# Two-layer graph network: edge messages, neighbour sums, node updates

A Trainium2 kernel in raw Bass, and a series of changes to it. Each change is traced through the code, then its result is given.

The kernel runs node and edge phases over 50000 nodes and 50000 edges, with one program per engine and, inside a block, semaphores as the only order between engines. In layer 1 the near programs treat 98 groups of four 128-edge tiles: the tensor engine finds window rows and turns gathered rows into `bank[s % 2]`, runs a two-stage MLP through `bank[2]` and `bank[3]`, sums messages per node in banks 4 and 5 and transposes the sums into banks 6 and 7, and the vector engine adds the sums into `c["agg"]`. `rounds_of_blocks` software-pipelines each engine: at step t every listed part runs for group t + offset, in list order, with its own offset. `count(s, k, back, ESLOTS)` is the group number plus one minus `back`, so a wait on it names the group whose instruction must have finished. Most near buffers have two slots chosen by `s % 2`, and each producer waits, itself or through earlier waits, for the last reader before it rewrites a slot.

## The inputs

The reference program's inputs, by name, type and shape:

~~~text
x: float32 [50000, 64]
src: int32 [50000]
dst: int32 [50000]
edge_weight: float32 [50000]
edge_weight_n2: float32 [50000]
L0_gnn_W: float32 [64, 64]
L0_gnn_b: float32 [64]
L0_gnn_deg_coeff: float32 [2]
L0_gnn_coeff_param: float32 [3]
L0_gnn_scale_param: float32 [1]
L1_gnn_mW1: float32 [128, 128]
L1_gnn_mb1: float32 [128]
L1_gnn_mW2: float32 [128, 64]
L1_gnn_mb2: float32 [64]
L1_gnn_uW1: float32 [128, 128]
L1_gnn_ub1: float32 [128]
L1_gnn_uW2: float32 [128, 64]
L1_gnn_ub2: float32 [64]
~~~

## The kernel

This version passes the check below. Parts that the changes do not touch are left out, as marked.

~~~python
import concourse.bass as bass
from concourse import mybir
from contextlib import ExitStack
FP32 = mybir.dt.float32
INT32 = mybir.dt.int32
BF16 = mybir.dt.bfloat16
FP16 = mybir.dt.float16
ALU = mybir.AluOpType
ACT = mybir.ActivationFunctionType
AX = mybir.AxisListType
P = 128
N = 50000
E = 50000
D = 64
DH = 128
R = 8
BLOCK = P * R
BLOCKS = -(-N // BLOCK)
LAST_BASE = N - BLOCK
SLOTS = 8
ROUNDS = BLOCKS // SLOTS
G = 4
ESLOTS = 4
TILES = 392
GROUPS = TILES // G
WK = 3
WINDOW = P * WK
NB = 392
AB = 4
SPAN = AB * P
LAST_AT = NB - AB
CLIP = 2000.0
CLAMPED = "prepare clamps it on the chip"
TRASH = N + P
ROWS = TRASH + G * P
SPARE = G + 1
CHUNKS = -(-TILES // P)
FULL = CHUNKS - 1
LAST_T = TILES - FULL * P
REST = E - FULL * P * P
REST_T, REST_E = REST // P, REST % P
EPS_LN = 1e-5
EPS_SIM = 1e-8
assert BLOCKS % SLOTS == 1 and SLOTS % 2 == 0 and GROUPS % 2 == 0 and TILES * P >= E and REST_E > 0
class Steps:
    def __init__(self, eng, sem, start=0):
        self.eng, self.sem, self.n, self.made = eng, sem, start, 0
    def mark(self, ins):
        self.n = self.n + 1
        self.made += 1
        ins.then_inc(self.sem, 1)
    def wait(self):
        self.eng.wait_ge(self.sem, self.n)
    def link(self, ins):
        self.mark(ins)
        self.wait()
class Semaphores:
    def __init__(self, nc):
        self.nc, self.ctx, self.made = nc, ExitStack(), []
    def new(self, name):
        self.made.append(self.ctx.enter_context(self.nc.semaphore(name)))
        return self.made[-1]
# ... lines 63 to 65 left out
            def _(sp):
                for sem in self.made:
                    sp.sem_clear(sem)
        self.ctx.close()
        self.ctx, self.made = ExitStack(), []
def began(k):
    return not isinstance(k, int) or k > 0
def count(s, k, back=0, slots=0):
    return (slots or SLOTS) * k + s + 1 - back
def has(s, k, back, slots=0):
    return not isinstance(k, int) or count(s, k, back, slots) > 0
def rows_of(tab, base, r=R):
    return tab[bass.ds(base, P * r), :].rearrange("(p r) d -> p (r d)", r=r)
def build(nc, x, src, dst, edge_weight, edge_weight_n2, W, b, deg_coeff, coeff_param, scale_param,
          mW1, mb1, mW2, mb2, uW1, ub1, uW2, ub2, out):
    ctx = ExitStack()
    with ctx:
        def sb(name, shape, dt=FP32):
            return ctx.enter_context(nc.sbuf_tensor(name, shape, dt))
        def table(name, shape):
            return nc.dram_tensor(name, shape, FP32, kind="Internal").ap()
        tabs = {name: table(name, [ROWS, D]) for name in ("wh", "x1", "h1", "agg")}
        tabs["ends"] = table("ends", [2, TILES, P])
        tabs["rel"] = nc.dram_tensor("rel", [TILES, P], FP16, kind="Internal").ap()
        c = dict(
            sems=Semaphores(nc),
            gathered=[[ctx.enter_context(nc.semaphore(f"e{layer}_gathered{s}")) for s in range(ESLOTS)]
                      for layer in range(2)],
            added=[[ctx.enter_context(nc.semaphore(f"e{layer}_added{s}")) for s in range(ESLOTS)]
# ... lines 95 to 117 left out
            bank=[ctx.enter_context(nc.psum_tensor(f"bank{i}", [P, 512], FP32)) for i in range(8)],
# ... lines 119 to 129 left out
def prepare(nc, c, tabs, src, dst, edge_weight, edge_weight_n2, W, b, deg_coeff, coeff_param,
            scale_param, mW1, mb1, mW2, mb2, uW1, ub1, uW2, ub2):
    with ExitStack() as ctx:
        def sb(name, shape, dt=FP32):
            return ctx.enter_context(nc.sbuf_tensor(name, shape, dt))
        def sem(name):
            return c["sems"].new(name)
# ... lines 137 to 150 left out
        TC = GROUPS * G
# ... lines 152 to 169 left out
        with nc.Block() as block:
# ... lines 171 to 196 left out
            def _(act):
# ... lines 198 to 219 left out
                act.wait_ge(soft_exp, 1)
                nc.scalar.activation(soft[2][:], soft[1][:], ACT.Ln, bias=1.0).then_inc(soft_log, 1)
                act.wait_ge(mlps_loaded, 10 * 16)
            @block.gpsimd
# ... lines 224 to 251 left out
            def _(pe):
# ... lines 253 to 268 left out
                nc.tensor.matmul(c["bank"][5][0:1, 0:CHUNKS], ones_col[:], short[:], start=True,
                                 stop=True).then_inc(first_done, 1)
                pe.wait_ge(first_row_ready, 1)
                nc.tensor.matmul(c["bank"][6][:, 0:TC], c["ones_row"][:], first_row[:], start=True,
                                 stop=True).then_inc(first_spread, 1)
                pe.wait_ge(rel_ready, 1)
                for ch in range(CHUNKS):
# ... lines 276 to 280 left out
            def _(dve):
# ... lines 282 to 346 left out
                steps.link(nc.vector.tensor_scalar(c["mix"][:], cps[2][:], soft[1][:, TC:TC + 1], None, ALU.mult))
def rounds_of_blocks(eng, parts, slots=0, blocks=0):
    slots, blocks = slots or SLOTS, blocks or BLOCKS
    full = blocks // slots
    lag = -min(offset for offset, _ in parts)
    first = 1 + max(1, -(-lag // slots))
    def steps(k):
        for j in range(slots):
            for offset, part in parts:
                s, r = (j + offset) % slots, k + (j + offset) // slots
                if not isinstance(k, int) or 0 <= r * slots + s < blocks:
                    part(s, r)
    for k in range(first):
        steps(k)
    with eng.Fori(first, full) as k:
        steps(k)
    for k in range(full, full + first + 1):
        steps(k)
def base_of(s, k):
    if isinstance(k, int) and k * SLOTS + s == BLOCKS - 1:
        return LAST_BASE
    return (k * SLOTS + s) * BLOCK
def rows(a):
    return a.rearrange("p (r d) -> p r d", d=D)
def by_row(a):
    return a.unsqueeze(2).to_broadcast([P, R, D])
class Slots:
    def __init__(self, nc, c, ctx, tag):
        self.nc, self.ctx, self.tag, self.all = nc, ctx, tag, c["sems"]
    def bufs(self, name, shape, n=SLOTS, dt=FP32):
        return [self.ctx.enter_context(self.nc.sbuf_tensor(f"{self.tag}_{name}{s}", shape, dt)) for s in range(n)]
    def sem(self, name):
        return self.all.new(f"{self.tag}_{name}")
    def sems(self, name, n=SLOTS):
        return [self.sem(f"{name}{s}") for s in range(n)]
class LayerNorm:
    def __init__(self, nc, c, slots, h):
        self.nc, self.c, self.h = nc, c, h
        self.x, self.xc, self.sq = (slots.bufs(n, [P, R * D]) for n in ("x", "xc", "sq"))
        self.total, self.mean, self.ssq, self.std, self.rstd = (
            slots.bufs(n, [P, R]) for n in ("total", "mean", "ssq", "std", "rstd"))
        self.x_in = slots.sems("x_in")
        (self.total_ready, self.mean_ready, self.xc_ready, self.sq_ready, self.ssq_ready,
         self.std_ready, self.rstd_ready, self.h_ready) = (
            slots.sem(n) for n in ("total_ready", "mean_ready", "xc_ready", "sq_ready", "ssq_ready",
                                    "std_ready", "rstd_ready", "h_ready"))
    def dve_total(self, dve, s, k):
        dve.wait_ge(self.x_in[s], 16 * (k + 1))
        self.nc.vector.tensor_reduce(self.total[s][:], rows(self.x[s][:]), AX.X,
                                     ALU.add).then_inc(self.total_ready, 1)
    def dve_mean(self, dve, s, k):
        dve.wait_ge(self.total_ready, count(s, k))
        self.nc.vector.tensor_scalar(self.mean[s][:], self.total[s][:], 1.0 / D, None,
                                     ALU.mult).then_inc(self.mean_ready, 1)
# ... lines 401 to 406 left out
    def act_square(self, act, s, k):
        act.wait_ge(self.xc_ready, count(s, k))
        if began(k):
            act.wait_ge(self.ssq_ready, count(s, k, SLOTS))
        self.nc.scalar.activation(self.sq[s][:], self.xc[s][:], ACT.Square).then_inc(self.sq_ready, 1)
    def dve_squares(self, dve, s, k):
        dve.wait_ge(self.sq_ready, count(s, k))
        self.nc.vector.tensor_reduce(self.ssq[s][:], rows(self.sq[s][:]), AX.X,
                                     ALU.add).then_inc(self.ssq_ready, 1)
    def act_std(self, act, s, k):
        act.wait_ge(self.ssq_ready, count(s, k))
        self.nc.scalar.activation(self.std[s][:], self.ssq[s][:], ACT.Sqrt, bias=self.c["eps_ln"][:, 0:1],
                                  scale=1.0 / D).then_inc(self.std_ready, 1)
    def dve_rstd(self, dve, s, k):
        dve.wait_ge(self.std_ready, count(s, k))
        self.nc.vector.reciprocal(self.rstd[s][:], self.std[s][:]).then_inc(self.rstd_ready, 1)
    def dve_h(self, dve, s, k):
        dve.wait_ge(self.rstd_ready, count(s, k))
        self.nc.vector.scalar_tensor_tensor(self.h[s], rows(self.xc[s][:]), 0.0, by_row(self.rstd[s][:]),
                                            ALU.max, ALU.mult).then_inc(self.h_ready, 1)
def node_phase0(nc, c, tabs, x):
    with ExitStack() as ctx:
# ... lines 429 to 449 left out
            def load(s, k):
                if began(k):
                    sp.wait_ge(x1_ready, count(s, k, SLOTS))
                sp.dma_start(ln.x[s][:], rows_of(x, base_of(s, k))).then_inc(ln.x_in[s], 16)
# ... lines 454 to 459 left out
            def mean(s, k):
                ln.dve_total(dve, s, k)
                ln.dve_mean(dve, s, k)
            def squares(s, k):
                ln.dve_squares(dve, s, k)
            def normed(s, k):
                if began(k):
                    dve.wait_ge(turned, count(s, k, SLOTS))
                ln.dve_rstd(dve, s, k)
                ln.dve_h(dve, s, k)
            rounds_of_blocks(dve, [(-2, squares), (0, mean), (-2, normed)])
        @block.gpsimd
        def _(pool):
            def begin_x1(s, k):
                pool.wait_ge(wh_ready, count(s, k))
                pool.wait_ge(x1_part, count(s, k))
                if began(k):
                    pool.wait_ge(stored[s], 32 * k)
                nc.gpsimd.tensor_tensor(x1[s][:], part[s][:], ln.x[s][:], ALU.add).then_inc(x1_ready, 1)
            rounds_of_blocks(pool, [(-1, lambda s, k: ln.pool_centre(pool, s, k)), (-6, begin_x1)])
        @block.scalar
        def _(act):
            def copy_hT(s, k):
                act.wait_ge(turned, count(s, k))
                if began(k):
                    act.wait_ge(wh_done, count(s, k, SLOTS))
                nc.scalar.copy(hT[s][:], turn_bank[s % 2][:]).then_inc(hT_ready, 1)
            def copy_wh(s, k):
                act.wait_ge(wh_done, count(s, k))
                if began(k):
                    act.wait_ge(stored[s], 32 * k)
                nc.scalar.copy(wh[s][:], wh_bank[s % 2][:]).then_inc(wh_ready, 1)
                if began(k):
                    act.wait_ge(x1_ready, count(s, k, SLOTS))
# ... lines 494 to 497 left out
        def _(pe):
            def turn(s, k):
                pe.wait_ge(ln.h_ready, count(s, k))
                if has(s, k, 2):
# ... lines 502 to 533 left out
            def load(s, k):
                if began(k):
                    sp.wait_ge(ln.xc_ready, count(s, k, SLOTS))
                sp.dma_start(ln.x[s][:], rows_of(tabs["x1"], base_of(s, k))).then_inc(ln.x_in[s], 16)
# ... lines 538 to 542 left out
            def normed(s, k):
                if began(k):
                    dve.wait_ge(stored[s], 16 * k)
                ln.dve_h(dve, s, k)
# ... lines 547 to 550 left out
        def _(pool):
            nc.gpsimd.memset(c["agg"][:], 0.0).then_inc(agg_clear, 1)
            rounds_of_blocks(pool, [(0, lambda s, k: ln.pool_centre(pool, s, k))])
            pool.wait_ge(agg_clear, 1)
        @block.scalar
        def _(act):
            rounds_of_blocks(act, [(-2, lambda s, k: ln.act_std(act, s, k)), (0, lambda s, k: ln.act_square(act, s, k))])
# ... lines 558 to 568 left out
def edge_programs(nc, block, c, tabs, near, far, layer):
# ... lines 570 to 576 left out
    def _(sp):
        def apart():
            edge_loads(nc, sp, c, tabs, far, layer, False)
            if layer == 1:
                for s in range(ESLOTS):
                    sp.wait_ge(far.added[s], 16 * G * -(-(GROUPS - s) // ESLOTS))
                sp.dma_start(c["agg"][:].rearrange("p (b d) -> p b d", d=D),
                             tabs["agg"][0:NB * P, :].rearrange("(b p) d -> p b d", p=P)).then_inc(far.numbers_in[0], 16)
                sp.wait_ge(far.numbers_in[0], 16 * (1 + -(-GROUPS // ESLOTS)))
        both_ways(sp, lambda: edge_loads(nc, sp, c, tabs, near, layer, True) if layer == 0 else near_sync(nc, sp, c, tabs, near),
                  apart)
    @block.gpsimd
    def _(pool):
        both_ways(pool, lambda: edge_pool(nc, pool, c, tabs, near, layer, True) if layer == 0 else near_pool(nc, pool, c, tabs, near),
                  lambda: edge_pool(nc, pool, c, tabs, far, layer, False))
    @block.vector
    def _(dve):
        both_ways(dve, lambda: edge_vector(nc, dve, c, near, layer, True) if layer == 0 else near_vector(nc, dve, c, near),
                  lambda: edge_vector(nc, dve, c, far, layer, False))
    @block.scalar
    def _(act):
        both_ways(act, lambda: edge_scalar(nc, act, c, near, layer, True) if layer == 0 else near_scalar(nc, act, c, near),
                  lambda: edge_scalar(nc, act, c, far, layer, False))
    @block.tensor
    def _(pe):
        both_ways(pe, lambda: edge_tensor(nc, pe, c, near, layer, True) if layer == 0 else near_tensor(nc, pe, c, near),
                  lambda: edge_tensor(nc, pe, c, far, layer, False))
class NearBuffers:
    def __init__(self, c, slots):
        def bufs(name, shape, n=ESLOTS, dt=FP32):
            return slots.bufs(f"near_{name}", shape, n, dt)
        self.rel = bufs("rel", [P, G * P], dt=FP16)
        self.window = bufs("window", [P, G, WK, D])
        self.ids = bufs("ids", [P, G], dt=INT32)
        self.source = bufs("source", [P, G, D])
        self.to_edge = bufs("to_edge", [P, WK, G * P], 2)
        self.to_node = bufs("to_node", [P, G, SPAN], 2, BF16)
        self.endsT, self.hid = bufs("endsT", [P, G * P], 2), bufs("hid", [P, G * P], 2)
        self.msgs, self.left = bufs("msgs", [P, G, D], 2), bufs("left", [P, G, D], 2)
        self.parts = bufs("parts", [P, 3, G, D], 2, BF16)
        self.sumsT = bufs("sumsT", [P, G // 2, SPAN], 2)
        self.rel_in, self.window_in, self.source_in = (
            slots.sems(f"near_{n}", ESLOTS) for n in ("rel_in", "window_in", "source_in"))
        (self.ids_ready, self.to_edge_ready, self.to_node_ready, self.found, self.turned, self.endsT_ready, self.hid_done,
         self.hid_ready, self.mlp_done, self.msgs_ready, self.summed, self.agg_ready, self.waited, self.high_ready, self.left_ready, self.mid_ready, self.low_ready,
         self.sumsT_ready, self.flipped) = (
            slots.sem(f"near_{n}") for n in ("ids_ready", "to_edge_ready", "to_node_ready", "found", "turned", "endsT_ready",
                                             "hid_done", "hid_ready", "mlp_done", "msgs_ready", "summed", "agg_ready", "waited", "high_ready",
                                             "left_ready", "mid_ready", "low_ready", "sumsT_ready", "flipped"))
def near_sync(nc, sp, c, tabs, t):
    def load(s, k):
        if has(s, k, ESLOTS, ESLOTS):
            sp.wait_ge(t.to_edge_ready, WK * count(s, k, ESLOTS, ESLOTS))
        sp.dma_start(t.rel[s][:], tabs["rel"][bass.ds((ESLOTS * k + s) * G, G), :].rearrange("t e -> (t e)")
                     .partition_broadcast(P)).then_inc(t.rel_in[s], 16)
        _, firsts = nc.values_load_multi_w_load_instructions(
            c["first_i"][0:1, bass.ds((ESLOTS * k + s) * G, G)], engines=(mybir.EngineType.SP,), min_val=0,
            max_val=ROWS - WINDOW, skip_runtime_bounds_check_because=CLAMPED)
        if has(s, k, ESLOTS, ESLOTS):
# ... lines 636 to 640 left out
def near_pool(nc, pool, c, tabs, t):
    def gather(s, k):
# ... lines 643 to 646 left out
        for j in range(G):
            pool.indirect_dma_start(
                out=t.source[s][:, j, :], out_offset=None, in_=tabs["h1"],
                in_offset=bass.IndirectOffsetOnAxis(ap=t.ids[s][:, j:j + 1], axis=0)).then_inc(t.source_in[s], 16)
    rounds_of_blocks(pool, [(0, gather)], ESLOTS, GROUPS)
def near_vector(nc, dve, c, t):
    bank = c["bank"]
    def ids(s, k):
        if has(s, k, ESLOTS, ESLOTS):
            dve.wait_ge(t.source_in[s], 16 * G * k)
        nc.vector.tensor_copy(t.ids[s][:], c["edge_i"][:, 0, bass.ds(ESLOTS * k + s, 1), :].rearrange("p a j -> p (a j)")
                              ).then_inc(t.ids_ready, 1)
    def to_edge(s, k, w):
        if w == 0:
            dve.wait_ge(t.rel_in[s], 16 * (k + 1))
            if has(s, k, 2, ESLOTS):
                dve.wait_ge(t.found, count(s, k, 2, ESLOTS))
        nc.vector.tensor_scalar(t.to_edge[s % 2][:, w, :], t.rel[s][:], c["in_window"][:, w:w + 1], None,
                                ALU.is_equal).then_inc(t.to_edge_ready, 1)
    def to_node(s, k, pair):
        if pair == 0 and has(s, k, 2, ESLOTS):
            dve.wait_ge(t.summed, 2 * count(s, k, 2, ESLOTS))
        for j in (pair, pair + 1):
            nc.vector.tensor_scalar(t.to_node[s % 2][:, j, :], c["in_span"][:],
                                    c["rel_col"][:, bass.ds(ESLOTS * k + s, 1), j:j + 1].rearrange("p a j -> p (a j)"), None,
                                    ALU.is_equal).then_inc(t.to_node_ready, 1)
    def bias(s, k):
        dve.wait_ge(t.mlp_done, count(s, k, 0, ESLOTS))
        nc.vector.tensor_tensor(t.msgs[s % 2][:], bank[3][:, 0:G * D].rearrange("p (j d) -> p j d", d=D),
                                c["mb2_row"][:, :].unsqueeze(1).to_broadcast([P, G, D]), ALU.add).then_inc(t.msgs_ready, 1)
    def leave(s, k):
        dve.wait_ge(t.high_ready, count(s, k, 0, ESLOTS))
        nc.vector.tensor_tensor(t.left[s % 2][:], t.msgs[s % 2][:], t.parts[s % 2][:, 0], ALU.subtract).then_inc(t.left_ready, 1)
    def low(s, k):
        dve.wait_ge(t.mid_ready, count(s, k, 0, ESLOTS))
        nc.vector.tensor_tensor(t.parts[s % 2][:, 2], t.left[s % 2][:], t.parts[s % 2][:, 1], ALU.subtract).then_inc(t.low_ready, 1)
    places = {}
    def place(s, k):
        places[s] = nc.values_load_multi_w_load_instructions(
            c["at_i"][0:1, bass.ds((ESLOTS * k + s) * G, G)], engines=(mybir.EngineType.DVE,), min_val=0,
            max_val=LAST_AT * D, skip_runtime_bounds_check_because=CLAMPED)[1]
    def add(s, k, j):
        if j % 2 == 0:
            dve.wait_ge(t.flipped, 2 * count(s, k, 1, ESLOTS) + j // 2 + 1)
        if j > 0 or has(s, k, 1, ESLOTS):
            dve.wait_ge(t.agg_ready, G * count(s, k, 1, ESLOTS) + j)
        here = c["agg"][:, bass.ds(places[s][j], AB * D)].rearrange("p (b d) -> p b d", d=D)
        sums = bank[6 + j // 2][:].rearrange("p (b h d) -> p b h d", h=2, d=D)[:, :, j % 2, :]
        nc.vector.tensor_tensor(here, sums, here, ALU.add).then_inc(t.agg_ready, 1)
    def of(part, i):
        return lambda s, k: part(s, k, i)
    rounds_of_blocks(dve, [(-6, place), (-6, of(add, 0)), (-1, of(to_edge, 0)), (-6, of(add, 1)), (-4, bias), (-6, of(add, 2)),
                           (-4, of(to_node, 0)), (-6, of(add, 3)), (-4, leave), (-4, of(to_node, 2)), (-1, of(to_edge, 1)),
                           (-1, of(to_edge, 2)), (0, ids), (-4, low)], ESLOTS, GROUPS)
def near_scalar(nc, act, c, t):
    bank = c["bank"]
    def copy_ends(s, k):
        act.wait_ge(t.turned, count(s, k, 0, ESLOTS))
        act.wait_ge(t.found, count(s, k, 0, ESLOTS))
        if has(s, k, 2, ESLOTS):
            act.wait_ge(t.hid_done, count(s, k, 2, ESLOTS))
        nc.scalar.copy(t.endsT[s % 2][:], bank[s % 2][:]).then_inc(t.endsT_ready, 1)
    def relu(s, k):
        act.wait_ge(t.hid_done, count(s, k, 0, ESLOTS))
        if has(s, k, 2, ESLOTS):
            act.wait_ge(t.mlp_done, count(s, k, 2, ESLOTS))
        nc.scalar.activation(t.hid[s % 2][:], bank[2][:], ACT.Relu, bias=c["mb1_col"][:, 0:1]).then_inc(t.hid_ready, 1)
    def high(s, k):
        act.wait_ge(t.msgs_ready, count(s, k, 0, ESLOTS))
        if has(s, k, 2, ESLOTS):
            act.wait_ge(t.summed, 2 * count(s, k, 2, ESLOTS))
        nc.scalar.copy(t.parts[s % 2][:, 0], t.msgs[s % 2][:]).then_inc(t.high_ready, 1)
    def mid(s, k):
        act.wait_ge(t.left_ready, count(s, k, 0, ESLOTS))
        nc.scalar.copy(t.parts[s % 2][:, 1], t.left[s % 2][:]).then_inc(t.mid_ready, 1)
    def copy_sums(s, k):
        for pair in range(G // 2):
            act.wait_ge(t.summed, 2 * count(s, k, 1, ESLOTS) + pair + 1)
            if has(s, k, 2, ESLOTS):
                act.wait_ge(t.flipped, 2 * count(s, k, 2, ESLOTS))
            nc.scalar.copy(t.sumsT[s % 2][:, pair, :], bank[4 + pair][:]).then_inc(t.sumsT_ready, 1)
    rounds_of_blocks(act, [(-4, relu), (-4, high), (-4, mid), (-5, copy_sums), (-2, copy_ends)], ESLOTS, GROUPS)
def near_tensor(nc, pe, c, t):
    bank = c["bank"]
    def find(s, k):
        pe.wait_ge(t.to_edge_ready, WK * count(s, k, 0, ESLOTS))
        pe.wait_ge(t.window_in[s], 16 * G * (k + 1))
        if has(s, k, 2, ESLOTS):
            pe.wait_ge(t.endsT_ready, count(s, k, 2, ESLOTS))
        for pair in range(0, G, 2):
            for w in range(WK):
                for j in (pair, pair + 1):
                    half = j % 2 * D
                    last = nc.tensor.matmul(bank[s % 2][half:half + D, j * P:(j + 1) * P], t.window[s][:, j, w, :],
                                            t.to_edge[s % 2][:, w, j * P:(j + 1) * P], start=w == 0, stop=w == WK - 1)
        last.then_inc(t.found, 1)
    def turn(s, k):
        pe.wait_ge(t.source_in[s], 16 * G * (k + 1))
        if has(s, k, 2, ESLOTS):
            pe.wait_ge(t.endsT_ready, count(s, k, 2, ESLOTS))
        for j in range(G):
            if j % 2:
                last = nc.tensor.transpose(bank[s % 2][0:D, j * P:(j + 1) * P], t.source[s][:, j, :], c["ident"][:])
            else:
                last = nc.tensor.matmul(bank[s % 2][D:2 * D, j * P:(j + 1) * P], t.source[s][:, j, :], c["ident"][:],
                                        start=True, stop=True)
        last.then_inc(t.turned, 1)
    def hidden(s, k):
        pe.wait_ge(t.endsT_ready, count(s, k, 0, ESLOTS))
        if has(s, k, 1, ESLOTS):
            pe.wait_ge(t.hid_ready, count(s, k, 1, ESLOTS))
        ends, to = (a.rearrange("p (j h e) -> p j h e", h=2, e=P) for a in (t.endsT[s % 2][:], bank[2][:]))
        for half, weights in enumerate((c["mw1"], c["mw1_odd"])):
            last = nc.tensor.matmul(to[:, :, half, :], weights[:], ends[:, :, half, :], start=True, stop=True)
        last.then_inc(t.hid_done, 1)
    def message(s, k):
        pe.wait_ge(t.hid_ready, count(s, k, 0, ESLOTS))
        if has(s, k, 1, ESLOTS):
            pe.wait_ge(t.msgs_ready, count(s, k, 1, ESLOTS))
        for j in range(G):
            last = nc.tensor.matmul(bank[3][:, j * D:(j + 1) * D], t.hid[s % 2][:, j * P:(j + 1) * P], c["mw2"][:],
                                    start=True, stop=True)
        last.then_inc(t.mlp_done, 1)
    def sums(s, k):
        pe.wait_ge(t.to_node_ready, G * count(s, k, 0, ESLOTS))
        pe.wait_ge(t.high_ready, count(s, k, 0, ESLOTS))
        pe.wait_ge(t.mid_ready, count(s, k, 0, ESLOTS))
        pe.wait_ge(t.low_ready, count(s, k, 0, ESLOTS))
        if has(s, k, 1, ESLOTS):
            pe.wait_ge(t.sumsT_ready, 2 * count(s, k, 1, ESLOTS))
        for pair in range(G // 2):
            for part in range(3):
                for half in range(2):
                    last = nc.tensor.matmul(bank[4 + pair][half * D:(half + 1) * D, :], t.parts[s % 2][:, part, 2 * pair + half, :],
                                            t.to_node[s % 2][:, 2 * pair + half, :], start=part == 0, stop=part == 2)
            last.then_inc(t.summed, 1)
    def flip(s, k):
        for pair in range(G // 2):
            pe.wait_ge(t.sumsT_ready, 2 * count(s, k, 1, ESLOTS) + pair + 1)
            if has(s, k, 1, ESLOTS):
                pe.wait_ge(t.agg_ready, G * count(s, k, 1, ESLOTS))
            for b in range(AB):
                last = nc.tensor.transpose(bank[6 + pair][:, b * P:(b + 1) * P], t.sumsT[s % 2][:, pair, b * P:(b + 1) * P],
                                           c["ident"][:])
            last.then_inc(t.flipped, 1)
    rounds_of_blocks(pe, [(-6, flip), (-4, message), (-5, sums), (-2, find), (-2, turn), (-3, hidden)], ESLOTS, GROUPS)
class EdgeBuffers:
    def __init__(self, c, slots, layer):
        def bufs(name, shape, dt=FP32):
            return slots.bufs(name, shape, ESLOTS, dt)
        self.src_at = layer
        self.dst_at = 1 - layer
        self.owners = bufs("owners", [P, G * P])
        if layer == 0:
            self.targets = bufs("targets", [P, G * P])
            self.window = bufs("window", [P, G, WK, D])
            self.window_row = bufs("window_row", [P, G, WK])
            self.onehot = bufs("onehot", [P, G, WK, P])
        self.ids = bufs("ids", [P, 2, G], INT32)
        self.ef = bufs("ef", [P, 3, G])
        self.ends = bufs("ends", [P, G, 2, D])
        self.same = bufs("same", [P, G * (G + 1) // 2, P], BF16)
        self.later = bufs("later", [P, G])
        self.trashed = bufs("trashed", [P, 2, G])
        self.to = bufs("to", [P, G], INT32)
        self.msgs, self.sums = bufs("msgs", [P, G, D]), bufs("sums", [P, G, D])
        self.parts, self.left = bufs("parts", [P, 3, G, D], BF16), bufs("left", [P, G, D])
        if layer == 0:
            self.prod, self.sq = bufs("prod", [P, G, D]), bufs("sq", [P, G, 2, D])
            self.dot, self.norm2, self.norm = bufs("dot", [P, G]), bufs("norm2", [P, G, 2]), bufs("norm", [P, G, 2])
            self.small = bufs("small", [P, 7, G])
        else:
            self.endsT, self.hid = bufs("endsT", [P, G * P]), bufs("hid", [P, G * P])
        self.numbers_in, self.window_in = (slots.sems(n, ESLOTS) for n in ("numbers_in", "window_in"))
        self.gathered, self.added = c["gathered"][layer], c["added"][layer]
        (self.onehot_ready, self.found, self.found_ready, self.same_ready, self.ids_ready, self.to_ready,
         self.msgs_ready, self.summed, self.sums_ready, self.steps, self.waited, self.row_ready,
         self.ef_ready, self.apart_ready, self.away_ready, self.zeroed,
         self.high_ready, self.left_ready, self.mid_ready, self.low_ready) = (
            slots.sem(n) for n in ("onehot_ready", "found", "found_ready", "same_ready", "ids_ready", "to_ready",
                                   "msgs_ready", "summed", "sums_ready", "steps", "waited", "row_ready",
                                   "ef_ready", "apart_ready", "away_ready", "zeroed",
                                   "high_ready", "left_ready", "mid_ready", "low_ready"))
        if layer == 0:
            self.norm2_ready, self.norm_ready = (
                slots.sem(n) for n in ("norm2_ready", "norm_ready"))
        else:
            self.turned, self.endsT_ready, self.hid_done, self.hid_ready, self.mlp_done = (
                slots.sem(n) for n in ("turned", "endsT_ready", "hid_done", "hid_ready", "mlp_done"))
        self.ends_used = self.msgs_ready if layer == 0 else self.turned
    def numbers(self, eng, s, k, near):
        eng.wait_ge(self.numbers_in[s], 16 * (2 if near else 1) * (k + 1))
    def all_gathered(self, eng, s, k, near):
        eng.wait_ge(self.gathered[s], 16 * G * (1 if near else 2) * (k + 1))
def same_block(j, i):
    return j * G - j * (j - 1) // 2 + (i - j)
def edge_loads(nc, sp, c, tabs, t, layer, near):
    table = tabs["wh" if layer == 0 else "h1"]
    def numbers(s, k, end):
        return tabs["ends"][end, bass.ds((ESLOTS * k + s) * G, G), :].rearrange("t e -> (t e)").partition_broadcast(P)
# ... lines 847 to 863 left out
    def clear(s, k):
        sp.dma_start(rows_of(tabs["agg"], (ESLOTS * k + s) * G * P, G), c["zeros"][:, 0:G * D]).then_inc(t.zeroed, 16)
# ... lines 866 to 870 left out
    if clears:
        sp.wait_ge(t.zeroed, 16 * (1 + GROUPS))
def edge_pool(nc, pool, c, tabs, t, layer, near):
    gathered_tab, added_tab = (tabs["wh"], tabs["x1"]) if layer == 0 else (tabs["h1"], tabs["agg"])
# ... lines 875 to 885 left out
    def scatter(s, k):
# ... lines 887 to 893 left out
        for j in range(G):
            pool.indirect_dma_start(
                out=added_tab, out_offset=bass.IndirectOffsetOnAxis(ap=t.to[s][:, j:j + 1], axis=0),
                in_=t.sums[s][:, j, :], in_offset=None, compute_op=ALU.add).then_inc(t.added[s], 16)
    rounds_of_blocks(pool, [(0, gather), (-3, scatter)], ESLOTS, GROUPS)
    for s in range(ESLOTS):
        pool.wait_ge(t.added[s], 16 * G * -(-(GROUPS - s) // ESLOTS))
def edge_vector(nc, dve, c, t, layer, near):
    dot_steps, weigh_steps = G, 8
    def of_group(a, s, k):
        return a[:, :, bass.ds(ESLOTS * k + s, 1), :].rearrange("p w a j -> p w (a j)")
    def ahead(s, k):
        if has(s, k, ESLOTS, ESLOTS):
            t.all_gathered(dve, s, k - 1, near)
        nc.vector.tensor_copy(t.ids[s][:], of_group(c["edge_i"], s, k)).then_inc(t.ids_ready, 1)
        if not near:
            return
        group = c["first_f"][:, bass.ds(ESLOTS * k + s, 1), :].rearrange("p a j -> p (a j)")
        nc.vector.tensor_tensor(
            t.window_row[s][:], group.unsqueeze(2).to_broadcast([P, G, WK]),
            c["in_window"][:, :].unsqueeze(1).to_broadcast([P, G, WK]), ALU.add).then_inc(t.row_ready, 1)
        dve.wait_ge(t.row_ready, count(s, k, 0, ESLOTS))
        t.numbers(dve, s, k, near)
# ... lines 917 to 937 left out
    def own_steps(s, k, before):
        return Steps(dve, t.steps, (dot_steps + weigh_steps) * (count(s, k, 0, ESLOTS) - 1) + before)
# ... lines 940 to 949 left out
    def weigh(s, k):
# ... lines 951 to 961 left out
        nc.vector.tensor_tensor(t.msgs[s][:], t.ends[s][:, :, 1, :], a[:, 0, :].unsqueeze(2).to_broadcast([P, G, D]),
                                ALU.mult).then_inc(t.msgs_ready, 1)
        assert steps.made == weigh_steps
    def bias(s, k):
        dve.wait_ge(t.mlp_done, count(s, k, 0, ESLOTS))
        nc.vector.tensor_tensor(t.msgs[s][:], c["bank"][4 + s % 2][:, 0:G * D].rearrange("p (j d) -> p j d", d=D),
                                c["mb2_row"][:, :].unsqueeze(1).to_broadcast([P, G, D]),
                                ALU.add).then_inc(t.msgs_ready, 1)
    def leave(s, k):
        dve.wait_ge(t.high_ready, count(s, k, 0, ESLOTS))
        nc.vector.tensor_tensor(t.left[s][:], t.msgs[s][:], t.parts[s][:, 0], ALU.subtract).then_inc(t.left_ready, 1)
    def low(s, k):
        dve.wait_ge(t.mid_ready, count(s, k, 0, ESLOTS))
        nc.vector.tensor_tensor(t.parts[s][:, 2], t.left[s][:], t.parts[s][:, 1], ALU.subtract).then_inc(t.low_ready, 1)
    def address(s, k):
# ... lines 977 to 982 left out
        if has(s, k, ESLOTS, ESLOTS):
            dve.wait_ge(t.added[s], 16 * G * k)
        nc.vector.tensor_tensor(t.to[s][:], t.trashed[s][:, 1, :], owner, ALU.add).then_inc(t.to_ready, 1)
    if layer == 0:
        parts = [(-3, leave), (0, ahead), (-3, low), (-1, match), (-2, compare), (-2, address), (-2, weigh)]
# ... lines 988 to 990 left out
def edge_scalar(nc, act, c, t, layer, near):
# ... lines 992 to 998 left out
    def norms(s, k):
# ... lines 1000 to 1002 left out
        if has(s, k, ESLOTS, ESLOTS):
            act.wait_ge(t.msgs_ready, count(s, k, ESLOTS, ESLOTS))
        for j in range(G):
            for end in range(2):
# ... lines 1007 to 1009 left out
        nc.scalar.activation(t.norm[s][:], t.norm2[s][:], ACT.Sqrt).then_inc(t.norm_ready, 1)
    def copy_ends(s, k):
        act.wait_ge(t.turned, count(s, k, 0, ESLOTS))
        nc.scalar.copy(t.endsT[s][:], bank[s % 2][:]).then_inc(t.endsT_ready, 1)
    def relu(s, k):
        act.wait_ge(t.hid_done, count(s, k, 0, ESLOTS))
        nc.scalar.activation(t.hid[s][:], bank[2 + s % 2][:], ACT.Relu,
                             bias=c["mb1_col"][:, 0:1]).then_inc(t.hid_ready, 1)
    def high(s, k):
        act.wait_ge(t.msgs_ready, count(s, k, 0, ESLOTS))
        if has(s, k, ESLOTS, ESLOTS):
            act.wait_ge(t.summed, count(s, k, ESLOTS, ESLOTS))
        nc.scalar.copy(t.parts[s][:, 0], t.msgs[s][:]).then_inc(t.high_ready, 1)
    def mid(s, k):
        act.wait_ge(t.left_ready, count(s, k, 0, ESLOTS))
        nc.scalar.copy(t.parts[s][:, 1], t.left[s][:]).then_inc(t.mid_ready, 1)
    def sums(s, k):
        act.wait_ge(t.summed, count(s, k, 0, ESLOTS))
        if has(s, k, ESLOTS, ESLOTS):
            act.wait_ge(t.added[s], 16 * G * k)
        nc.scalar.copy(t.sums[s][:].rearrange("p j d -> p (j d)"), bank[6 + s % 2][:, 0:G * D]).then_inc(t.sums_ready, 1)
    if layer == 0:
        parts = [(-3, mid), (-2, norms), (-3, sums)] + [(-1, found)] * near + [(-2, high)]
# ... lines 1033 to 1035 left out
def edge_tensor(nc, pe, c, t, layer, near):
    bank = c["bank"]
    def bank_free(s, k):
        if has(s, k, 2, ESLOTS):
            pe.wait_ge(t.found_ready if layer == 0 else t.endsT_ready, count(s, k, 2, ESLOTS))
    def find(s, k):
        pe.wait_ge(t.onehot_ready, count(s, k, 0, ESLOTS))
        pe.wait_ge(t.window_in[s], 16 * G * (k + 1))
        bank_free(s, k)
        for j in range(G):
            for w in range(WK):
                window, onehot = t.window[s][:, j, w, :], t.onehot[s][:, j, w, :]
                if layer == 0:
                    last = nc.tensor.matmul(bank[s % 2][:, j * D:(j + 1) * D], onehot, window,
                                            start=w == 0, stop=w == WK - 1)
                else:
                    last = nc.tensor.matmul(bank[s % 2][0:D, j * P:(j + 1) * P], window, onehot,
                                            start=w == 0, stop=w == WK - 1)
        last.then_inc(t.found, 1)
    def turn(s, k):
        t.all_gathered(pe, s, k, near)
        if not near:
# ... lines 1058 to 1065 left out
        last.then_inc(t.turned, 1)
    def hidden(s, k):
        pe.wait_ge(t.endsT_ready, count(s, k, 0, ESLOTS))
        if has(s, k, 2, ESLOTS):
            pe.wait_ge(t.hid_ready, count(s, k, 2, ESLOTS))
        nc.tensor.matmul(bank[2 + s % 2][:], c["mw1"][:], t.endsT[s][:], start=True,
                         stop=True).then_inc(t.hid_done, 1)
    def message(s, k):
        pe.wait_ge(t.hid_ready, count(s, k, 0, ESLOTS))
        if has(s, k, 2, ESLOTS):
            pe.wait_ge(t.msgs_ready, count(s, k, 2, ESLOTS))
        for j in range(G):
            last = nc.tensor.matmul(bank[4 + s % 2][:, j * D:(j + 1) * D], t.hid[s][:, j * P:(j + 1) * P],
                                    c["mw2"][:], start=True, stop=True)
        last.then_inc(t.mlp_done, 1)
    def sums(s, k):
        pe.wait_ge(t.same_ready, G * count(s, k, 0, ESLOTS))
        pe.wait_ge(t.high_ready, count(s, k, 0, ESLOTS))
        pe.wait_ge(t.mid_ready, count(s, k, 0, ESLOTS))
        pe.wait_ge(t.low_ready, count(s, k, 0, ESLOTS))
        if has(s, k, 2, ESLOTS):
            pe.wait_ge(t.sums_ready, count(s, k, 2, ESLOTS))
        for i in range(G):
            for j in range(i + 1):
                for part in range(3):
                    last = nc.tensor.matmul(bank[6 + s % 2][:, i * D:(i + 1) * D], t.same[s][:, same_block(j, i), :],
                                            t.parts[s][:, part, j, :], start=j == 0 and part == 0,
                                            stop=j == i and part == 2)
        last.then_inc(t.summed, 1)
# ... lines 1095 to 1099 left out
def node_phase2(nc, c, tabs, out):
    with ExitStack() as ctx:
        slots = Slots(nc, c, ctx, "n2")
        H = BLOCK // 2
# ... lines 1104 to 1115 left out
        def fours(s, k):
            return s % 4, 2 * k + s // 4
# ... lines 1118 to 1128 left out
            def load(s, k):
                if began(k):
                    sp.wait_ge(turned, count(s, k, SLOTS))
                sp.dma_start(hs[s][:, :, 0, :], tabs["h1"][bass.ds((k * SLOTS + s) * BLOCK, BLOCK), :]
                             .rearrange("(r p) d -> p r d", p=P)).then_inc(h1_in[s], 16)
# ... lines 1134 to 1143 left out
        def _(pool):
            def bias(s, k):
                i, r = fours(s, k)
                pool.wait_ge(x1_in[i], 16 * (r + 1))
                nc.gpsimd.tensor_tensor(x1[i][:], x1[i][:], c["ub2_row"][:, :].unsqueeze(1).to_broadcast([P, R, D]),
                                        ALU.add).then_inc(x1_biased, 1)
            rounds_of_blocks(pool, [(0, bias)])
        def earlier(eng, sem, s, k, per=1):
            if has(s, k, 2):
                eng.wait_ge(sem, per * count(s, k, 2))
        @block.scalar
        def _(act):
            def low(s, k):
                act.wait_ge(turned, count(s, k))
                earlier(act, hid_done, s, k)
                nc.scalar.copy(hsT[s % 2][:, 0:H], bank[0][:]).then_inc(low_ready, 1)
            def relu(s, k):
                act.wait_ge(hid_done, count(s, k))
                earlier(act, mlp_done, s, k)
                for i in range(2):
                    nc.scalar.activation(hid[s % 2][:, :, i * P // 2:(i + 1) * P // 2].rearrange("h r p -> h p r"),
                                         hid_bank[s % 2][i][:].rearrange("h (p r) -> h p r", r=R), ACT.Relu,
                                         bias=c["ub1_col"][:, 0:1]).then_inc(hid_ready, 1)
            rounds_of_blocks(act, [(-1, low), (-2, relu)])
        @block.vector
        def _(dve):
            def beside(s, k):
                if began(k):
                    dve.wait_ge(turned, count(s, k, SLOTS))
                nc.vector.tensor_copy(hs[s][:, :, 1, :], c["agg"][:, bass.ds((k * SLOTS + s) * R * D, R * D)]
                                      .rearrange("p (r d) -> p r d", d=D)).then_inc(beside_ready, 1)
            def high(s, k):
                dve.wait_ge(turned, count(s, k))
                earlier(dve, hid_done, s, k)
                nc.vector.tensor_copy(hsT[s % 2][:, H:2 * H], bank[1][:]).then_inc(high_ready, 1)
# ... lines 1179 to 1215 left out
_INS = ['x', 'src', 'dst', 'edge_weight', 'edge_weight_n2', 'L0_gnn_W', 'L0_gnn_b', 'L0_gnn_deg_coeff',
        'L0_gnn_coeff_param', 'L0_gnn_scale_param', 'L1_gnn_mW1', 'L1_gnn_mb1', 'L1_gnn_mW2', 'L1_gnn_mb2',
        'L1_gnn_uW1', 'L1_gnn_ub1', 'L1_gnn_uW2', 'L1_gnn_ub2']
def kernel(**inputs):
# ... lines 1220 to 1225 left out
    for name in _INS:
        a = _np.ascontiguousarray(inputs[name])
        arrays[f"in_{name}_dram"] = a
        args.append(nc.dram_tensor(f"in_{name}_dram", a.shape, _mybir.dt.from_np(a.dtype), kind="ExternalInput").ap())
    out = nc.dram_tensor("out_dram", (N, D), FP32, kind="ExternalOutput").ap()
# ... lines 1231 to 1234 left out
~~~

## The check

Each version is built for the chip and then run in the instruction-level simulator with its race detector on. The run must end, and the outputs must be finite and agree with the reference within bounds. A version can fail by a data race (a PSUM bank conflict among them), a semaphore race, a deadlock, NaN or inf, wrong values, a read of memory that it has not written, or a refusal by the build. The simulator fills memory that was never written with NaN and refuses most reads of bytes that still belong to an earlier tile.

## Change 1, to the kernel above

~~~diff
--- before.py
+++ after.py
@@ -611,7 +611,7 @@
         self.source = bufs("source", [P, G, D])
         self.to_edge = bufs("to_edge", [P, WK, G * P], 2)
         self.to_node = bufs("to_node", [P, G, SPAN], 2, BF16)
-        self.endsT, self.hid = bufs("endsT", [P, G * P], 2), bufs("hid", [P, G * P], 2)
+        self.endsT, self.hid = bufs("endsT", [P, G * P]), bufs("hid", [P, G * P], 2)
         self.msgs, self.left = bufs("msgs", [P, G, D], 2), bufs("left", [P, G, D], 2)
         self.parts = bufs("parts", [P, 3, G, D], 2, BF16)
         self.sumsT = bufs("sumsT", [P, G // 2, SPAN], 2)
@@ -672,7 +672,7 @@
                                     ALU.is_equal).then_inc(t.to_node_ready, 1)
     def bias(s, k):
         dve.wait_ge(t.mlp_done, count(s, k, 0, ESLOTS))
-        nc.vector.tensor_tensor(t.msgs[s % 2][:], bank[3][:, 0:G * D].rearrange("p (j d) -> p j d", d=D),
+        nc.vector.tensor_tensor(t.msgs[s % 2][:], bank[3][:, s % 2 * G * D:(s % 2 + 1) * G * D].rearrange("p (j d) -> p j d", d=D),
                                 c["mb2_row"][:, :].unsqueeze(1).to_broadcast([P, G, D]), ALU.add).then_inc(t.msgs_ready, 1)
     def leave(s, k):
         dve.wait_ge(t.high_ready, count(s, k, 0, ESLOTS))
@@ -695,17 +695,17 @@
         nc.vector.tensor_tensor(here, sums, here, ALU.add).then_inc(t.agg_ready, 1)
     def of(part, i):
         return lambda s, k: part(s, k, i)
-    rounds_of_blocks(dve, [(-6, place), (-6, of(add, 0)), (-1, of(to_edge, 0)), (-6, of(add, 1)), (-4, bias), (-6, of(add, 2)),
-                           (-4, of(to_node, 0)), (-6, of(add, 3)), (-4, leave), (-4, of(to_node, 2)), (-1, of(to_edge, 1)),
-                           (-1, of(to_edge, 2)), (0, ids), (-4, low)], ESLOTS, GROUPS)
+    rounds_of_blocks(dve, [(-12, place), (-12, of(add, 0)), (-8, bias), (-12, of(add, 1)), (-8, of(to_node, 0)),
+                           (-12, of(add, 2)), (-8, leave), (-12, of(add, 3)), (-8, of(to_node, 2)), (0, ids), (-8, low),
+                           (-2, of(to_edge, 0)), (-2, of(to_edge, 1)), (-2, of(to_edge, 2))], ESLOTS, GROUPS)
 def near_scalar(nc, act, c, t):
     bank = c["bank"]
     def copy_ends(s, k):
         act.wait_ge(t.turned, count(s, k, 0, ESLOTS))
         act.wait_ge(t.found, count(s, k, 0, ESLOTS))
-        if has(s, k, 2, ESLOTS):
-            act.wait_ge(t.hid_done, count(s, k, 2, ESLOTS))
-        nc.scalar.copy(t.endsT[s % 2][:], bank[s % 2][:]).then_inc(t.endsT_ready, 1)
+        if has(s, k, ESLOTS, ESLOTS):
+            act.wait_ge(t.hid_done, count(s, k, ESLOTS, ESLOTS))
+        nc.scalar.copy(t.endsT[s][:], bank[s % 2][:]).then_inc(t.endsT_ready, 1)
     def relu(s, k):
         act.wait_ge(t.hid_done, count(s, k, 0, ESLOTS))
         if has(s, k, 2, ESLOTS):
@@ -725,7 +725,7 @@
             if has(s, k, 2, ESLOTS):
                 act.wait_ge(t.flipped, 2 * count(s, k, 2, ESLOTS))
             nc.scalar.copy(t.sumsT[s % 2][:, pair, :], bank[4 + pair][:]).then_inc(t.sumsT_ready, 1)
-    rounds_of_blocks(act, [(-4, relu), (-4, high), (-4, mid), (-5, copy_sums), (-2, copy_ends)], ESLOTS, GROUPS)
+    rounds_of_blocks(act, [(-10, copy_sums), (-8, high), (-4, copy_ends), (-8, mid), (-6, relu)], ESLOTS, GROUPS)
 def near_tensor(nc, pe, c, t):
     bank = c["bank"]
     def find(s, k):
@@ -745,26 +745,25 @@
         if has(s, k, 2, ESLOTS):
             pe.wait_ge(t.endsT_ready, count(s, k, 2, ESLOTS))
         for j in range(G):
-            if j % 2:
-                last = nc.tensor.transpose(bank[s % 2][0:D, j * P:(j + 1) * P], t.source[s][:, j, :], c["ident"][:])
-            else:
-                last = nc.tensor.matmul(bank[s % 2][D:2 * D, j * P:(j + 1) * P], t.source[s][:, j, :], c["ident"][:],
-                                        start=True, stop=True)
+            half = D - j % 2 * D
+            last = nc.tensor.matmul(bank[s % 2][half:half + D, j * P:(j + 1) * P], t.source[s][:, j, :], c["ident"][:],
+                                    start=True, stop=True)
         last.then_inc(t.turned, 1)
     def hidden(s, k):
         pe.wait_ge(t.endsT_ready, count(s, k, 0, ESLOTS))
         if has(s, k, 1, ESLOTS):
             pe.wait_ge(t.hid_ready, count(s, k, 1, ESLOTS))
-        ends, to = (a.rearrange("p (j h e) -> p j h e", h=2, e=P) for a in (t.endsT[s % 2][:], bank[2][:]))
+        ends, to = (a.rearrange("p (j h e) -> p j h e", h=2, e=P) for a in (t.endsT[s][:], bank[2][:]))
         for half, weights in enumerate((c["mw1"], c["mw1_odd"])):
             last = nc.tensor.matmul(to[:, :, half, :], weights[:], ends[:, :, half, :], start=True, stop=True)
         last.then_inc(t.hid_done, 1)
     def message(s, k):
         pe.wait_ge(t.hid_ready, count(s, k, 0, ESLOTS))
-        if has(s, k, 1, ESLOTS):
-            pe.wait_ge(t.msgs_ready, count(s, k, 1, ESLOTS))
+        if has(s, k, 2, ESLOTS):
+            pe.wait_ge(t.msgs_ready, count(s, k, 2, ESLOTS))
         for j in range(G):
-            last = nc.tensor.matmul(bank[3][:, j * D:(j + 1) * D], t.hid[s % 2][:, j * P:(j + 1) * P], c["mw2"][:],
+            at = (s % 2 * G + j) * D
+            last = nc.tensor.matmul(bank[3][:, at:at + D], t.hid[s % 2][:, j * P:(j + 1) * P], c["mw2"][:],
                                     start=True, stop=True)
         last.then_inc(t.mlp_done, 1)
     def sums(s, k):
@@ -789,7 +788,7 @@
                 last = nc.tensor.transpose(bank[6 + pair][:, b * P:(b + 1) * P], t.sumsT[s % 2][:, pair, b * P:(b + 1) * P],
                                            c["ident"][:])
             last.then_inc(t.flipped, 1)
-    rounds_of_blocks(pe, [(-6, flip), (-4, message), (-5, sums), (-2, find), (-2, turn), (-3, hidden)], ESLOTS, GROUPS)
+    rounds_of_blocks(pe, [(-9, sums), (-11, flip), (-7, message), (-3, find), (-3, turn), (-5, hidden)], ESLOTS, GROUPS)
 class EdgeBuffers:
     def __init__(self, c, slots, layer):
         def bufs(name, shape, dt=FP32):
~~~

The edit gives `endsT` four slots, splits `bank[3]` into halves by group parity with a two-group wait in `message`, replaces the transposes in `turn` by identity matmuls, and re-spaces the vector, scalar and tensor schedules. Two things are to be checked: whether `message` and `bias` never touch `bank[3]` in conflict, and whether every wait under the new offsets is met by an instruction that can issue first.

`message` writes `bank[3][:, at:at + D]`, columns 0 to 255 for even groups and 256 to 511 for odd ones. `bias` reads its group's half on all 128 partitions. Both halves lie in one 2 KiB bank. The guard is now `pe.wait_ge(t.msgs_ready, count(s, k, 2, ESLOTS))`, so group g waits for `bias` of g - 2, and group 1, whose count is 0, waits for none.

Group 1's `message` also waits for `hid_ready` 2, set by `relu` in scalar step 7; the first scalar wait on `msgs_ready`, in `high` of group 0, is in step 8. The last vector result that the tensor engine awaits before group 1's `message` is `to_edge` of group 4, vector step 6; `bias` of group 0 is in vector step 8. `mlp_done` 1 releases that `bias`, and nothing keeps `message` of group 1 from writing meanwhile. The Trainium skill's page "PSUM — Partial Sum Buffer" counts this as a collision even at disjoint columns.

The new offsets stall nothing: vector and scalar waits on the tensor engine reach back at least one step. The unordered pair on `bank[3]` decides.

Verdict: it fails with a data race.

Result: the version failed with a data race.

~~~text
PsumBankConflict: PSUM bank conflict (core 0): PE WRITE(bank3) and the earlier DVE READ(bank3) both use PSUM bank 3, partitions 0-31, and nothing orders them: the earlier instruction is DVE instruction #3116 and engine PE is only synchronized with DVE instructions through #3111. Two engines may not access one 2048-byte PSUM bank within the same 32-partition quadrant at the same time, reads included and whether or not their bytes overlap (here partitions 0-127 on DVE and 0-127 on PE): the bank is one single-ported RAM per partition and the hardware does not arbitrate. On trn2 the NEFF runs to completion and NRT reports TRAINIUM_NC_ERROR_TYPE_PSUM_COLLISION (NRT_EXEC_COMPLETED_WITH_ERR, code 1004), a colliding read can return corrupted data and a colliding Activation or DVE write is mostly dropped; measured for every pairing of a PE write, an Activation read or write and a DVE read or write in one block, clean across quadrants and across banks. Order the two with a semaphore wait, or put them on different banks. (neuron-cc's scheduler fences such pairs, in a pass concourse does not run; Tile serializes the accesses to each PSUM bank.)
[cut]
~~~

## Change 2, to the kernel above

~~~diff
--- before.py
+++ after.py
@@ -611,7 +611,7 @@
         self.source = bufs("source", [P, G, D])
         self.to_edge = bufs("to_edge", [P, WK, G * P], 2)
         self.to_node = bufs("to_node", [P, G, SPAN], 2, BF16)
-        self.endsT, self.hid = bufs("endsT", [P, G * P], 2), bufs("hid", [P, G * P], 2)
+        self.endsT, self.hid = bufs("endsT", [P, G * P]), bufs("hid", [P, G * P], 2)
         self.msgs, self.left = bufs("msgs", [P, G, D], 2), bufs("left", [P, G, D], 2)
         self.parts = bufs("parts", [P, 3, G, D], 2, BF16)
         self.sumsT = bufs("sumsT", [P, G // 2, SPAN], 2)
@@ -695,17 +695,17 @@
         nc.vector.tensor_tensor(here, sums, here, ALU.add).then_inc(t.agg_ready, 1)
     def of(part, i):
         return lambda s, k: part(s, k, i)
-    rounds_of_blocks(dve, [(-6, place), (-6, of(add, 0)), (-1, of(to_edge, 0)), (-6, of(add, 1)), (-4, bias), (-6, of(add, 2)),
-                           (-4, of(to_node, 0)), (-6, of(add, 3)), (-4, leave), (-4, of(to_node, 2)), (-1, of(to_edge, 1)),
-                           (-1, of(to_edge, 2)), (0, ids), (-4, low)], ESLOTS, GROUPS)
+    rounds_of_blocks(dve, [(-12, place), (-12, of(add, 0)), (-8, bias), (-12, of(add, 1)), (-8, of(to_node, 0)),
+                           (-12, of(add, 2)), (-8, leave), (-12, of(add, 3)), (-8, of(to_node, 2)), (0, ids), (-8, low),
+                           (-2, of(to_edge, 0)), (-2, of(to_edge, 1)), (-2, of(to_edge, 2))], ESLOTS, GROUPS)
 def near_scalar(nc, act, c, t):
     bank = c["bank"]
     def copy_ends(s, k):
         act.wait_ge(t.turned, count(s, k, 0, ESLOTS))
         act.wait_ge(t.found, count(s, k, 0, ESLOTS))
-        if has(s, k, 2, ESLOTS):
-            act.wait_ge(t.hid_done, count(s, k, 2, ESLOTS))
-        nc.scalar.copy(t.endsT[s % 2][:], bank[s % 2][:]).then_inc(t.endsT_ready, 1)
+        if has(s, k, ESLOTS, ESLOTS):
+            act.wait_ge(t.hid_done, count(s, k, ESLOTS, ESLOTS))
+        nc.scalar.copy(t.endsT[s][:], bank[s % 2][:]).then_inc(t.endsT_ready, 1)
     def relu(s, k):
         act.wait_ge(t.hid_done, count(s, k, 0, ESLOTS))
         if has(s, k, 2, ESLOTS):
@@ -725,7 +725,7 @@
             if has(s, k, 2, ESLOTS):
                 act.wait_ge(t.flipped, 2 * count(s, k, 2, ESLOTS))
             nc.scalar.copy(t.sumsT[s % 2][:, pair, :], bank[4 + pair][:]).then_inc(t.sumsT_ready, 1)
-    rounds_of_blocks(act, [(-4, relu), (-4, high), (-4, mid), (-5, copy_sums), (-2, copy_ends)], ESLOTS, GROUPS)
+    rounds_of_blocks(act, [(-6, relu), (-8, high), (-10, copy_sums), (-4, copy_ends), (-8, mid)], ESLOTS, GROUPS)
 def near_tensor(nc, pe, c, t):
     bank = c["bank"]
     def find(s, k):
@@ -745,17 +745,15 @@
         if has(s, k, 2, ESLOTS):
             pe.wait_ge(t.endsT_ready, count(s, k, 2, ESLOTS))
         for j in range(G):
-            if j % 2:
-                last = nc.tensor.transpose(bank[s % 2][0:D, j * P:(j + 1) * P], t.source[s][:, j, :], c["ident"][:])
-            else:
-                last = nc.tensor.matmul(bank[s % 2][D:2 * D, j * P:(j + 1) * P], t.source[s][:, j, :], c["ident"][:],
-                                        start=True, stop=True)
+            half = D - j % 2 * D
+            last = nc.tensor.matmul(bank[s % 2][half:half + D, j * P:(j + 1) * P], t.source[s][:, j, :], c["ident"][:],
+                                    start=True, stop=True)
         last.then_inc(t.turned, 1)
     def hidden(s, k):
         pe.wait_ge(t.endsT_ready, count(s, k, 0, ESLOTS))
         if has(s, k, 1, ESLOTS):
             pe.wait_ge(t.hid_ready, count(s, k, 1, ESLOTS))
-        ends, to = (a.rearrange("p (j h e) -> p j h e", h=2, e=P) for a in (t.endsT[s % 2][:], bank[2][:]))
+        ends, to = (a.rearrange("p (j h e) -> p j h e", h=2, e=P) for a in (t.endsT[s][:], bank[2][:]))
         for half, weights in enumerate((c["mw1"], c["mw1_odd"])):
             last = nc.tensor.matmul(to[:, :, half, :], weights[:], ends[:, :, half, :], start=True, stop=True)
         last.then_inc(t.hid_done, 1)
@@ -789,7 +787,7 @@
                 last = nc.tensor.transpose(bank[6 + pair][:, b * P:(b + 1) * P], t.sumsT[s % 2][:, pair, b * P:(b + 1) * P],
                                            c["ident"][:])
             last.then_inc(t.flipped, 1)
-    rounds_of_blocks(pe, [(-6, flip), (-4, message), (-5, sums), (-2, find), (-2, turn), (-3, hidden)], ESLOTS, GROUPS)
+    rounds_of_blocks(pe, [(-9, sums), (-11, flip), (-3, find), (-3, turn), (-7, message), (-5, hidden)], ESLOTS, GROUPS)
 class EdgeBuffers:
     def __init__(self, c, slots, layer):
         def bufs(name, shape, dt=FP32):
~~~

The edit gives `endsT` four slots, replaces the transposes in `turn` by identity matmuls, and re-spaces the vector, scalar and tensor schedules with offsets down to -12. Two things are to be checked: whether no cycle of waits joins the three reordered engine programs, and whether each two-slot buffer, such as `hid`, `parts` and `sumsT`, is rewritten only after its last reader has finished.

At step t the vector engine needs `flip` of group t - 12, `message` of t - 8, `sums` of t - 10 and `find` of t - 4. Tensor offsets -11, -7, -9 and -3 put all four in tensor step t - 1. The scalar engine needs `hidden` of t - 6 and `turn` of t - 4 besides, also step t - 1. Between those two engines the chain is `bias`, `high`, `leave`, `mid`, `low`, which both lists follow. Tensor step t needs vector and scalar steps up to t only, so no circle closes.

Take group 10. `relu` rewrites `hid[0]` after `mlp_done` 9, when `message` of group 8 has read it. `high` rewrites `parts[0]` after `summed` 18, both pairs of `sums` for group 8, which had itself waited for `low_ready` 9. `copy_sums` rewrites `sumsT[0]` after `flipped` 18. `copy_ends` rewrites `endsT[2]`, last filled for group 6, after `hid_done` 7. `bias` reuses `msgs[0]` behind `low` of group 8, whose `mid_ready` wait follows `high` and `leave`. `to_edge[0]` and `to_node[0]` are rewritten after `found` 9 and `summed` 18, and `leave` rewrites `left[0]` after `high_ready` 11, which follows those same `sums`. Every last reader has finished.

Verdict: it passes the check.

Result: the version passed the check.

## Change 3, on top of change 2

~~~diff
--- before.py
+++ after.py
@@ -745,9 +745,11 @@
         if has(s, k, 2, ESLOTS):
             pe.wait_ge(t.endsT_ready, count(s, k, 2, ESLOTS))
         for j in range(G):
-            half = D - j % 2 * D
-            last = nc.tensor.matmul(bank[s % 2][half:half + D, j * P:(j + 1) * P], t.source[s][:, j, :], c["ident"][:],
-                                    start=True, stop=True)
+            if j % 2:
+                last = nc.tensor.transpose(bank[s % 2][0:D, j * P:(j + 1) * P], t.source[s][:, j, :], c["ident"][:])
+            else:
+                last = nc.tensor.matmul(bank[s % 2][D:2 * D, j * P:(j + 1) * P], t.source[s][:, j, :], c["ident"][:],
+                                        start=True, stop=True)
         last.then_inc(t.turned, 1)
     def hidden(s, k):
         pe.wait_ge(t.endsT_ready, count(s, k, 0, ESLOTS))
~~~

The edit makes `turn` use a transpose for odd `j` and an identity matmul for even `j`, in place of identity matmuls throughout. Two things are to be checked: whether each form puts the transposed `source` at the partitions and columns of `bank[s % 2]` that `hidden` expects through `endsT`, and whether the values `find` left elsewhere in that bank survive until `copy_ends`.

`t.source[s][:, j, :]` is a [128, 64] FP32 block. The identity matmul forms `source.T @ ident`, and the transpose is that same product, [64, 128]. For odd `j` the old `half` was 64 - 64 = 0, and the transpose names `0:D`; for even `j` it was 64, and the matmul names `D:2 * D`. Columns are `j * P:(j + 1) * P` in both. `copy_ends` copies the whole bank, and `hidden` splits its columns by the parity of `j`, so each weight matrix meets the same rows.

`find` writes columns of `j` at partitions `j % 2 * D` upward, `turn` at the other 64, so the eight blocks are disjoint. `find` precedes `turn`, and the Trainium skill's page "TensorE: Matmul & The Clock Gate" states that matmuls complete in program order, so its three-step sums are closed. Its page "PSUM — Partial Sum Buffer" says a starting write clears bits and leaves data. The next user, `find` of group g + 2, waits for `endsT_ready` g + 1, after `copy_ends` has read the bank.

Verdict: it passes the check.

Result: the version passed the check.

## Change 4, on top of change 2

~~~diff
--- before.py
+++ after.py
@@ -787,7 +787,7 @@
                 last = nc.tensor.transpose(bank[6 + pair][:, b * P:(b + 1) * P], t.sumsT[s % 2][:, pair, b * P:(b + 1) * P],
                                            c["ident"][:])
             last.then_inc(t.flipped, 1)
-    rounds_of_blocks(pe, [(-9, sums), (-11, flip), (-3, find), (-3, turn), (-7, message), (-5, hidden)], ESLOTS, GROUPS)
+    rounds_of_blocks(pe, [(-9, sums), (-11, flip), (-7, message), (-3, find), (-3, turn), (-5, hidden)], ESLOTS, GROUPS)
 class EdgeBuffers:
     def __init__(self, c, slots, layer):
         def bufs(name, shape, dt=FP32):
~~~

The edit moves `message` ahead of `find` and `turn` in the tensor engine's order and keeps every offset. Two things are to be checked: whether the `msgs_ready` count that `message` waits for can be reached without the `find` and `turn` now behind it, and whether `hid_ready` for its group comes from a `relu` that needs no later tensor instruction.

Take `message` of group 10, tensor step 17. Its `msgs_ready` 10 comes from `bias` of group 9, vector step 17. Ahead of that in the step stand `place` and `add` of group 5, which needs `flip` of group 5 from tensor step 16; `bias` itself needs `message` of group 9, also step 16. The last parts of vector step 16 are `to_edge` of group 14, awaiting `find` of group 12, tensor step 15. The `find` and `turn` now behind `message` are those of group 14, and none of these waits asks for them.

`hid_ready` 11 comes from `relu` of group 10, first in scalar step 16. It needs `hidden` of group 10 and `message` of group 8, both tensor step 15. Scalar step 15 before it holds `copy_ends` of group 11, fed by tensor step 14, and `mid` of group 7, fed by vector step 15.

The moved work keeps its data apart: `message` uses `bank[3]` and `hid[0]`, while `find` and `turn` use `bank[0]`. Their takers, `copy_ends` of group 14 and `to_edge` of group 16, stand in step 18.

Verdict: it passes the check.

Result: the version passed the check.

## Change 5, on top of change 2

~~~diff
--- before.py
+++ after.py
@@ -703,9 +703,9 @@
     def copy_ends(s, k):
         act.wait_ge(t.turned, count(s, k, 0, ESLOTS))
         act.wait_ge(t.found, count(s, k, 0, ESLOTS))
-        if has(s, k, ESLOTS, ESLOTS):
-            act.wait_ge(t.hid_done, count(s, k, ESLOTS, ESLOTS))
-        nc.scalar.copy(t.endsT[s][:], bank[s % 2][:]).then_inc(t.endsT_ready, 1)
+        if has(s, k, 2, ESLOTS):
+            act.wait_ge(t.hid_done, count(s, k, 2, ESLOTS))
+        nc.scalar.copy(t.endsT[s % 2][:], bank[s % 2][:]).then_inc(t.endsT_ready, 1)
     def relu(s, k):
         act.wait_ge(t.hid_done, count(s, k, 0, ESLOTS))
         if has(s, k, 2, ESLOTS):
~~~

The edit makes `copy_ends` write `endsT[s % 2]` and wait for `hid_done` two groups back, instead of `endsT[s]` and `ESLOTS` groups back. Two things are to be checked: whether the `hid_done` count covers the last reader of the slot being overwritten, and whether `hidden` reads the slot that `copy_ends` filled for the same group.

`copy_ends` of group g now waits for `hid_done` g - 1, so `hidden` has finished for every group up to g - 2. It writes `endsT[0]` or `endsT[1]`. `hidden` reads `endsT[0]` only for slot 0 and `endsT[1]` only for slot 1, so the last reader is two or four groups back, and both distances are covered. Nothing is overwritten early, and `hidden` of g - 2 stands one tensor step before this copy, so nothing stalls.

`bufs("endsT", [P, G * P])` allocates `ESLOTS` = 4 slots, and `hidden` still takes `t.endsT[s][:]`. Groups 0 and 1 agree, because there `s` equals `s % 2`. For group 2, `copy_ends` fills `endsT[0]` and raises `endsT_ready` to 3. `hidden` of group 2 waits for exactly that 3, is released, and reads `endsT[2]`.

No instruction writes `endsT[2]` or `endsT[3]` at any time, so the first read of `endsT[2]` meets bytes that this tensor never received. The semaphore count is right and the address is not; a chip would multiply foreign data into the messages.

Verdict: it reads memory that it has not written, or goes out of bounds.

Result: the version read memory that it had not written, or went out of bounds.

~~~text
RuntimeError: Attempt to read data for sbuf tensor e1_near_endsT2 (id: 349) accessed memory that's potentially conflicting with
  - n1_xc6 (line 377, 
~~~

## Change 6, on top of change 2

~~~diff
--- before.py
+++ after.py
@@ -725,7 +725,7 @@
             if has(s, k, 2, ESLOTS):
                 act.wait_ge(t.flipped, 2 * count(s, k, 2, ESLOTS))
             nc.scalar.copy(t.sumsT[s % 2][:, pair, :], bank[4 + pair][:]).then_inc(t.sumsT_ready, 1)
-    rounds_of_blocks(act, [(-6, relu), (-8, high), (-10, copy_sums), (-4, copy_ends), (-8, mid)], ESLOTS, GROUPS)
+    rounds_of_blocks(act, [(-10, copy_sums), (-8, high), (-4, copy_ends), (-8, mid), (-6, relu)], ESLOTS, GROUPS)
 def near_tensor(nc, pe, c, t):
     bank = c["bank"]
     def find(s, k):
~~~

The edit reorders the scalar engine's parts to `copy_sums`, `high`, `copy_ends`, `mid`, `relu`, with offsets unchanged. Two things are to be checked: whether `hidden` can still get `hid_ready` when `relu` issues behind `mid` and its `left_ready` wait, and whether the `summed` and `flipped` counts that `copy_sums` awaits can be reached without the scalar work now behind it.

Take `hidden` of group 10, tensor step 15, which needs `hid_ready` 10 from `relu` of group 9, now last in scalar step 15. Ahead of it stand `copy_sums` of group 5, `high` of 7, `copy_ends` of 11 and `mid` of 7. `mid` needs `leave` of group 7 in vector step 15, which needs `high` of 7, already ahead of `mid`. The vector parts before that `leave` ask for `flip` of 3, `message` of 7 and `sums` of 5, all tensor step 14. `copy_ends` asks for `find` and `turn` of 11, and `relu` for `hidden` of 9, also step 14. So `relu` issues without tensor step 15.

`copy_sums` of group 10, scalar step 20, awaits `summed` 22 and `flipped` 18, that is `sums` of 10 and `flip` of 8, both tensor step 19. `sums` needs `low` of 10 from vector step 18 and `copy_sums` of 9 from scalar step 19. `flip` needs `add` of 7, vector step 19, whose preceding `leave` of 11 needs `high` of 11, scalar step 19. Nothing behind `copy_sums` in step 20 is asked for.

Verdict: it passes the check.

Result: the version passed the check.
